# A change to a kernel

A Trainium2 kernel in raw Bass. Each change is traced through the code before it is run; then its result is given, and at the end why.

## The inputs

From the reference program:

~~~python
kernel_name = 'mk_conv_preact_d2_conv_nhwc256_r4_dc814e'
~~~

The reference program's inputs, by name, type and shape:

~~~text
x: float32 [32, 32, 32, 64]
L0_conv_q: float32 [2, 16]
L0_conv_Wk: float32 [64, 32]
L0_conv_Wv: float32 [64, 32]
L0_conv_Wmlp: float32 [32, 4]
L0_conv_alpha: float32 []
L0_conv_We: float32 [4, 3, 3, 64, 64]
L0_conv_be: float32 [4, 64]
L1_conv_t_in_w: float32 [256, 64]
L1_conv_t_conv_w: float32 [128, 4]
L1_conv_t_conv_b: float32 [128]
L1_conv_t_xproj_w: float32 [36, 128]
L1_conv_t_dt_w: float32 [128, 4]
L1_conv_t_dt_b: float32 [128]
L1_conv_t_A_log: float32 [128, 16]
L1_conv_t_D: float32 [128]
L1_conv_t_out_w: float32 [64, 128]
L1_conv_d_in_w: float32 [256, 64]
L1_conv_d_conv_w: float32 [128, 4]
L1_conv_d_conv_b: float32 [128]
L1_conv_d_xproj_w: float32 [36, 128]
L1_conv_d_dt_w: float32 [128, 4]
L1_conv_d_dt_b: float32 [128]
L1_conv_d_A_log: float32 [128, 16]
L1_conv_d_D: float32 [128]
L1_conv_d_out_w: float32 [64, 128]
~~~

## The kernel

This version passes the check below. Parts that the changes do not touch are left out, as marked.

~~~python
from contextlib import ExitStack
import concourse.bass as bass
from concourse import mybir
IMAGES, SIDE, CH = 32, 32, 64
HEADS, DIM_HEAD, EXPERTS, STEPS = 2, 16, 4, 3
PIX = SIDE * SIDE // 2
ROWS2 = SIDE // 2
INNER, STATES, TAPS = 128, 16, 4
SEQS = PIX // SIDE
UNITS = IMAGES * 4
MAIN, ANTI = 3 * 128, 3 * 64
PHASES = 2 * STEPS
PAD = TAPS - 1
WIDE = SIDE + PAD
def build(nc, x_in, wk, q, wvT, wmlp, alpha, we, be, mamba_w, out, mid_x, mid_n):
# ... lines 16 to 19 left out
    def sb(name, shape, dt=f32):
        return ctx.enter_context(nc.sbuf_tensor(name, shape, dt))
    def sem(name):
        return ctx.enter_context(nc.semaphore(name))
    with ctx:
# ... lines 25 to 83 left out
        with ExitStack() as setup_ctx:
# ... lines 85 to 111 left out
            def _(dve):
# ... lines 113 to 149 left out
                nc.vector.tensor_tensor(wk_sb[:], wk_sb[:], q_sb[:], ALU.mult).then_inc(dve_chain, 1)
# ... lines 151 to 153 left out
                for par in range(2):
                    rows = slice(64 * par, 64 * par + 64)
                    for n in range(HEADS):
                        at = 8 * par + 4 * n
# ... lines 158 to 165 left out
                for par in range(2):
                    rows = slice(64 * par, 64 * par + 64)
                    for n in range(HEADS):
                        at = 64 + 8 * par + 4 * n
# ... lines 170 to 205 left out
def stage1(nc, x_in, mid_x, norm_rows, c):
# ... lines 207 to 209 left out
    TEAM = 4
# ... lines 211 to 215 left out
    with ctx:
        def sb(name, shape, dt=f32):
            return ctx.enter_context(nc.sbuf_tensor(name, shape, dt))
        def sem(name):
            return ctx.enter_context(nc.semaphore(name))
        team, two = range(TEAM), range(2)
# ... lines 222 to 262 left out
        fresh_in = [sem(f"s1_fresh{g}") for g in two]
        x_loaded = [sem(f"s1_x_loaded{g}") for g in two]
        stored = [sem(f"s1_stored{g}") for g in two]
# ... lines 266 to 301 left out
        def ge(eng, s, value):
            if not isinstance(value, int) or value > 0:
                eng.wait_ge(s, value)
        def each_phase(eng, slot):
            for k in range(PHASES - 1):
                slot(0, k, False, True)
            with eng.Fori(0, BODIES - 1) as i:
                slot(i, PHASES - 1, True, True)
                for k in range(PHASES - 1):
                    slot(i + 1, k, True, True)
            slot(BODIES - 1, PHASES - 1, True, False)
        def norm_in_phase(i, k, before, after):
            if k == PHASES - 1:
                return (4 * i + 2, "in", 0) if after else None
            if k == 0:
                return (4 * i - 1 if before else 1, "in", 1)
            if k in (1, 2) and before:
                return (4 * i - 1 + k, "out", k - 1)
            return None
        def conv_taken(eng, i, k, a):
            if k < PHASES - 2:
                ge(eng, x_step, 16 * i + (4 * k + a + 1))
            else:
                ge(eng, x1_ready, 8 * i + (4 * (k - PHASES + 2) + a + 1))
        @block.sync
        def _(sp):
# ... lines 328 to 339 left out
            def turn(body):
                for g in two:
# ... lines 342 to 344 left out
            for g in two:
                fetch_fresh(0, g)
            sp.wait_ge(zeroed, ZEROS)
            for g in two:
                fetch(0, g)
            for g in two:
                sp.wait_ge(x_norm, g + 1)
                fetch_fresh(1, g)
            with sp.Fori(0, BODIES - 2) as i:
                for g in two:
# ... lines 355 to 358 left out
            for g in two:
                store(BODIES - 1, g)
            for g in two:
                sp.wait_ge(stored[g], 32 * TEAM * BODIES)
        @block.tensor
        def _(pe):
# ... lines 365 to 372 left out
            def score(i, k, a):
                g, t = k % 2, k // 2
                P = i * PHASES + k
                if a == 0:
                    ge(pe, parts_ready, P)
# ... lines 378 to 393 left out
            def modulation(P, a):
                pe.wait_ge(mod_w_ready, P + 1)
                ge(pe, padded_ready, 4 * P + a - 1)
                nc.tensor.matmul(p_modul[a % 2][:], mod_w[:, a, :], attn[:], start=True, stop=True).then_inc(modul_done, 1)
            def conv_main(i, k, a):
# ... lines 399 to 404 left out
                elif k:
                    conv_taken(pe, i, k - 1, a + 1)
                elif not isinstance(i, int) or i:
                    conv_taken(pe, i - 1, PHASES - 1, a + 1)
                for dx in range(3):
                    nc.tensor.matmul(bank[:], w_mixed[g][a][:, 0, dx, :], padded[g][a][:, :, dx:dx + SIDE],
                                     start=(dx == 0), stop=False)
            def conv_anti(i, k, a):
# ... lines 413 to 415 left out
                for dx in range(3):
                    mm = nc.tensor.matmul(bank[:], w_mixed[g][a][:, 1, dx, :], shifted[g][a][:, :, dx:dx + SIDE],
                                          start=False, stop=(dx == 2))
                mm.then_inc(conv_done, 1)
            def slot(i, k, before, after):
                norm = norm_in_phase(i, k, before, after)
                P = i * PHASES + k
                last = (i, k - 1) if k else (i - 1, PHASES - 1)
                runs_conv = k > 0 or before
                if runs_conv:
                    conv_main(*last, 0)
                score(i, k, TEAM - 1)
                swap(P)
                if norm:
                    group_mean(norm[0])
                if runs_conv:
                    conv_anti(*last, 0)
                total(P)
                if norm:
                    group_var(norm[0])
                if runs_conv:
                    conv_main(*last, 1)
                logits(P)
                modulation(P, 0)
                modulation(P, 1)
                if runs_conv:
                    conv_anti(*last, 1)
                    conv_main(*last, 2)
                modulation(P, 2)
                if runs_conv:
                    conv_anti(*last, 2)
                modulation(P, 3)
                if runs_conv:
                    conv_main(*last, 3)
                    conv_anti(*last, 3)
                if after:
                    for a in range(TEAM - 1):
                        score(*((i, k + 1) if k < PHASES - 1 else (i + 1, 0)), a)
# ... lines 454 to 459 left out
            each_phase(pe, slot)
# ... lines 461 to 468 left out
        def _(act):
# ... lines 470 to 479 left out
            def scale_experts(P, a):
                ge(act, w_ready, 4 * P + a - 1)
                b = a % 2
                nc.scalar.mul(mix0[b][:], c["we"][:, 0, :], wsel[:, a, 0:1]).then_inc(scaled, 1)
            def shift(P, g, a):
                ge(act, conv_done, 4 * (P - 2) + a + 1)
# ... lines 486 to 490 left out
            def slot(i, k, before, after):
                P, g = i * PHASES + k, k % 2
                norm = norm_in_phase(i, k, before, after)
                steps = 1 <= k <= PHASES - 2
                act.wait_ge(neg_top_ready, P + 1)
                ge(act, modul_done, 4 * P)
                nc.scalar.activation(attn[:], p_route[0:R, :], ACT.Exp, bias=neg_top[:],
                                     accum_out=parts[0:R, 1:2]).then_inc(exp_done, 1)
                if steps:
                    step_out(i, k - 1, 0)
                act.wait_ge(wexp_in, P + 1)
                nc.scalar.activation(prob[:], logit[:], ACT.Exp, scale=1.0 / 1.5).then_inc(wexp_done, 1)
                if norm:
                    group_root(norm[0])
                if steps:
                    step_out(i, k - 1, 1)
                act.wait_ge(wsel_ready, P + 1)
                scale_experts(P, 0)
                scale_experts(P, 1)
                if steps:
                    step_out(i, k - 1, 2)
                shift(P, g, 0)
                scale_experts(P, 2)
                shift(P, g, 1)
                if steps:
                    step_out(i, k - 1, 3)
                scale_experts(P, 3)
                shift(P, g, 2)
                shift(P, g, 3)
            group_root(0)
            act.wait_ge(zeroed, ZEROS)
            each_phase(act, slot)
# ... lines 523 to 525 left out
        def _(pool):
            for g in two:
                for a in team:
                    nc.gpsimd.memset(padded[g][a][:, :, 0:1], 0.0).then_inc(zeroed, 1)
                    nc.gpsimd.memset(padded[g][a][:, :, SIDE + 1:], 0.0).then_inc(zeroed, 1)
                    nc.gpsimd.memset(xn[g][a][:, :, 0:PAD], 0.0).then_inc(zeroed, 1)
        @block.vector
        def _(dve):
# ... lines 534 to 551 left out
            def norm_variance_in(n):
# ... lines 553 to 555 left out
                chain(nc.vector.tensor_tensor(gn[:, 2, :], gn[:, 1, :], gn[:, 1, :], ALU.mult))
# ... lines 557 to 560 left out
            def norm_apply(n, src, dst, finish):
                dve.wait_ge(gn_rs, n + 1)
                for src_r, dst_r in ((5, 8), (8, 9)):
                    chain(nc.vector.tensor_tensor(gn[:, 6, :], gn[:, src_r, :], gn[:, src_r, :], ALU.mult))
                    chain(nc.vector.tensor_tensor(gn[:, 6, :], gn[:, 6, :], gn[:, 3, :], ALU.mult))
                    chain(nc.vector.tensor_scalar(gn[:, 6, :], gn[:, 6, :], -0.5, 1.5, ALU.mult, ALU.add))
                    chain(nc.vector.tensor_tensor(gn[:, dst_r, :], gn[:, 6, :], gn[:, src_r, :], ALU.mult))
                for a in team:
                    to = dst[a][:] if finish is x_norm else dst[a][:, :, PAD:]
                    x = src[a][:] if finish is x_norm else src[a][:].rearrange("p (j w) -> p j w", w=SIDE)
                    o = nc.vector.tensor_scalar(to, x, gn[:, 0, a:a + 1], gn[:, 9, a:a + 1],
                                                ALU.subtract, ALU.mult)
# ... lines 573 to 587 left out
            def slot(i, k, before, after):
                g, t = k % 2, k // 2
                P = i * PHASES + k
                if k == PHASES - 1 and not isinstance(i, int):
# ... lines 592 to 594 left out
                elif k == PHASES - 1:
                    assert n_links[0] == LINKS, n_links[0]
                    n_links[0], n_links[1] = 0, (BODIES - 1) * LINKS + loop_start[0]
                norm = norm_in_phase(i, k, before, after)
# ... lines 599 to 605 left out
                elif k == 0 and before:
# ... lines 607 to 620 left out
                nc.vector.scalar_tensor_tensor(neg_top[:], top[0:R, :], -1.0, p_small[0:R, P_SWAP],
                                               ALU.mult, ALU.min).then_inc(neg_top_ready, 1)
                if 1 <= k <= 2 * (STEPS - 1):
                    chain(nc.vector.scalar_tensor_tensor(allowed[1 - g][:, :, 0:3], rank[:, :, 0:3], 0.5,
                                                         allowed[1 - g][:, :, 0:3], ALU.is_gt, ALU.mult))
                    chain(nc.vector.tensor_scalar(penalty[1 - g][:], allowed[1 - g][:], -1.0, 1e9, ALU.add, ALU.mult))
# ... lines 627 to 629 left out
                nc.vector.tensor_tensor_reduce(
                    out=scrap[:], in0=p_route[64:64 + R, :], in1=attn[:], scale=1.0, scalar=0.0,
                    op0=ALU.mult, op1=ALU.add, accum_out=parts[0:R, 0:1]).then_inc(parts_ready, 1)
                dve.wait_ge(sum_done, P + 1)
                chain(nc.vector.reciprocal(r[:], p_small[0:R, P_SUM][:, 1:2]))
                chain(nc.vector.tensor_tensor(ratio[:], p_small[0:R, P_SUM][:, 0:1], r[:], ALU.mult))
                nc.vector.tensor_scalar(ratios[:], c["pick"][:].rearrange("p a e -> p (a e)"), ratio[:], None, ALU.mult).then_inc(ratios_ready, 1)
                chain(nc.vector.tensor_scalar(kmap[:], r[:], float(PIX), c["gain"][0:R, 3:4], ALU.mult, ALU.mult))
                ge(dve, modul_done, 4 * P)
                nc.vector.tensor_scalar(mod_w[:].rearrange("p a c -> p (a c)"),
                                        c["spread"][:].rearrange("p a c -> p (a c)"), kmap[:], None,
                                        ALU.mult).then_inc(mod_w_ready, 1)
                if norm:
                    norm_variance(number)
                def modulate(a):
                    dve.wait_ge(modul_done, 4 * P + a + 1)
                    ge(dve, conv_done, 4 * (P - 2) + a + 1)
                    nc.vector.scalar_tensor_tensor(padded[g][a][:, :, 1:SIDE + 1],
                                                   p_modul[a % 2][:].rearrange("p (j w) -> p j w", j=ROWS2), 1.0,
                                                   xc[g][a][:].rearrange("p (j w) -> p j w", j=ROWS2),
                                                   ALU.add, ALU.mult).then_inc(padded_ready, 1)
                dve.wait_ge(logit_done, P + 1)
                chain(nc.vector.tensor_tensor(logit[:], p_small[:, P_LOGIT].rearrange("p (a e) -> p a e", e=EXPERTS),
                                              allowed[g][:], ALU.mult))
                chain(nc.vector.tensor_tensor(logit[:], logit[:], penalty[g][:], ALU.add))
                chain(nc.vector.reduce_max(col[:, 0, :], logit[:], X))
                def per_image(j):
                    return col[:, j, :].unsqueeze(2).broadcast_to([128, TEAM, EXPERTS])
# ... lines 658 to 662 left out
                chain(nc.vector.tensor_tensor(prob[:], prob[:], per_image(2), ALU.mult))
                w_e = prob[:].unsqueeze(3).broadcast_to([128, TEAM, EXPERTS, EXPERTS])
                w_j = prob[:].unsqueeze(2).broadcast_to([128, TEAM, EXPERTS, EXPERTS])
                nc.vector.tensor_tensor(above[:], w_j, w_e, ALU.is_gt)
                chain(nc.vector.tensor_tensor(equal[:], w_j, w_e, ALU.is_equal))
                chain(nc.vector.tensor_tensor(equal[:], equal[:],
                                              c["tie"][:].unsqueeze(1).broadcast_to([128, TEAM, EXPERTS, EXPERTS]), ALU.mult))
                chain(nc.vector.tensor_tensor(above[:], above[:], equal[:], ALU.add))
                chain(nc.vector.reduce_sum(rank[:], above[:], X))
                chain(nc.vector.scalar_tensor_tensor(chosen[:], rank[:], 1.5, prob[:], ALU.is_lt, ALU.mult))
# ... lines 673 to 675 left out
                ge(dve, w_ready, 4 * P)
                nc.vector.tensor_tensor(wsel[:], chosen[:], per_image(5), ALU.mult).then_inc(wsel_ready, 1)
                modulate(1)
                dve.wait_ge(wsel_ready, P + 1)
                chain(nc.vector.tensor_tensor(bias_e[:], wsel[:],
                                              c["be"][:].unsqueeze(1).broadcast_to([128, TEAM, EXPERTS]), ALU.mult))
# ... lines 682 to 684 left out
                def mix_first(a):
                    dve.wait_ge(scaled, 4 * P + a + 1)
                    nc.vector.scalar_tensor_tensor(mix0[a % 2][:], c["we"][:, 1, :], wsel[:, a, 1:2], mix0[a % 2][:],
                                                   ALU.mult, ALU.add).then_inc(mix_ready, 1)
                def mix_second(a):
                    dve.wait_ge(mix_ready, 8 * P + (1, 2, 5, 6)[a])
                    nc.vector.scalar_tensor_tensor(mix0[a % 2][:], c["we"][:, 2, :], wsel[:, a, 2:3], mix0[a % 2][:],
                                                   ALU.mult, ALU.add).then_inc(mix_ready, 1)
                def mix_last(a):
                    dve.wait_ge(mix_ready, 8 * P + (3, 4, 7, 8)[a])
                    ge(dve, conv_done, 4 * (P - 2) + a + 1)
                    nc.vector.scalar_tensor_tensor(w_mixed[g][a][:].rearrange("p m d c -> p (m d c)"), c["we"][:, 3, :],
                                                   wsel[:, a, 3:4], mix0[a % 2][:], ALU.mult, ALU.add).then_inc(w_ready, 1)
# ... lines 698 to 716 left out
            for g in two:
# ... lines 718 to 722 left out
            each_phase(dve, slot)
# ... lines 724 to 728 left out
def stage2(nc, mid_x, norm_rows, out, c):
    f32, bf16 = mybir.dt.float32, mybir.dt.bfloat16
    ACT, ALU = mybir.ActivationFunctionType, mybir.AluOpType
    ident, wi_rows, wi_cols, w_rows, w_cols, d_diag, wcb, wbc, wdt, wdtb, wa, wo = (
        c[k] for k in ("ident", "wi_rows", "wi_cols", "w_rows", "w_cols", "d_diag", "wcb", "wbc", "wdt", "wdtb", "wa", "wo"))
    N = STATES
    HALF = SIDE // 2
    ROWS, COLS = 0, 1
    BODIES = IMAGES - 2
    TURN = 5
    DEEP = 8
    LAG = 5
    AHEAD = 4
    CHUNK = 2
# ... lines 743 to 754 stand in the diff
            return ctx.enter_context(nc.sbuf_tensor(name, shape, dt))
        def ps(name):
            return ctx.enter_context(nc.psum_tensor(name, [128, 512], f32))
        def sem(name):
            return ctx.enter_context(nc.semaphore(name))
        norm_in = [sb(f"norm_in{h}", [128, SEQS * WIDE]) for h in range(2)]
        resid = sb("resid", [128, PIX])
        rows_out = sb("rows_out", [128, SIDE, ROWS2])
        cols_in = sb("cols_in", [128, SIDE, ROWS2 + 2])
        result = sb("result", [128, ROWS2, SIDE])
        two, four = range(2), range(4)
        gate = [sb(f"gate{n}", [128, PIX]) for n in four]
        xconv = [sb(f"xconv{b}", [128, PIX]) for b in two]
        soft = sb("soft", [128, PIX])
# ... lines 769 to 775 stand in the diff
        bc_scratch = [nc.dram_tensor(f"bc_scratch{b}", (STATES, 2, PIX), f32, kind="Internal").ap() for b in two]
        pool_drive = [sb(f"pool_drive{b}", [128, 2, PIX]) for b in two]
        read = sb("read", [128, DEEP, PIX])
        gated = [sb(f"gated{b}", [128, PIX]) for b in two]
        p_a, p_b = ps("p_a"), ps("p_b")
        p_dtx = ps("p_dtx")
        p_drive = ctx.enter_context(nc.psum_tensor("p_drive", [128, 4, 512], f32))
        p_y = ps("p_y")
        norm_loaded = [sem(f"norm_loaded{h}") for h in two]
        resid_loaded = sem("resid_loaded")
        out_stored = sem("out_stored")
        conv_done = sem("conv_done")
# ... lines 788 to 800 left out
        bc_loaded = [sem(f"bc_loaded{k}") for k in range(CHUNKS)]
# ... lines 802 to 804 left out
        drive_moved = sem("drive_moved")
        decay_done = sem("decay_done")
        drive_done = sem("drive_done")
        scan_done = sem("scan_done")
        read_done = sem("read_done")
# ... lines 810 to 813 left out
        cols_ready = sem("cols_ready")
        decay_zeroed = sem("decay_zeroed")
        def ge(eng, s, value):
            if not isinstance(value, int) or value > 0:
                eng.wait_ge(s, value)
        def gate_of(unit):
            m, half, image = unit
            if m == ROWS:
                return half + 2 * image if isinstance(image, int) and image < 2 else half + 2
            return half + 2 * (image - IMAGES + 2) if isinstance(image, int) and image >= IMAGES - 2 else half
        def each_unit(eng, slot):
            first = [(ROWS, v % 2, v // 2) for v in range(4)]
# ... lines 826 to 842 stand in the diff
            def spread_bc(i, unit, b):
                def at(per, more):
                    return per * unit + more if i is None else 4 * per * i + (per * unit + more)
                sp.wait_ge(rows_copied, at(1, 1))
                for j in two:
                    if j:
                        ge(sp, read_done, at(PAIRS, 1 - PAIRS))
                    sp.dma_start(bc_scratch[b][:, j, :], bc_rows[b][STATES * j:STATES * j + STATES, :]).then_inc(rows_stored, 16)
                sp.wait_ge(rows_stored, at(32, 32))
                for k in range(CHUNKS):
                    if k:
                        ge(sp, read_done, at(PAIRS, k + 1 - PAIRS))
                    part = bc_scratch[b][CHUNK * k:CHUNK * k + CHUNK].rearrange("s j n -> (s j n)")
                    sp.dma_start(bc_all[:, CHUNK * k:CHUNK * k + CHUNK, :, :].rearrange("p s j n -> p (s j n)"),
                                 part.partition_broadcast(128)).then_inc(bc_loaded[k], 16)
            def fetch_norm(image, before):
                for h in two:
                    ge(sp, z_done, before + h)
# ... lines 861 to 863 left out
            def store(image):
                sp.wait_ge(left, 4 * image + 6 if not isinstance(image, int) or image < IMAGES - 1 else UNITS)
# ... lines 866 to 886 left out
            for n in range(BODIES - 1, IMAGES):
                for v in range(4 if n == BODIES - 1 else 3):
                    if n < IMAGES - 1:
                        spread_bc(None, 4 * n + 5 + v, (v + 1) % 2)
                    if v == 2:
                        store(n)
                        if n < IMAGES - 1:
                            fetch_resid(n + 1)
            sp.wait_ge(out_stored, 16 * IMAGES)
        @block.tensor
        def _(pe):
            def rows_of(half):
                return norm_in[half][:].rearrange("p (q t) -> p q t", t=WIDE)
            def project_conv(u, unit):
                m, half, image = unit
                if m == ROWS:
                    pe.wait_ge(norm_loaded[half], 32 * image + 32)
                else:
                    pe.wait_ge(cols_ready, image + 1)
                ge(pe, left, u - 2)
                ge(pe, rows_copied, u)
                if m == ROWS:
                    for pair in two:
                        mm = nc.tensor.matmul(p_a[:], w_rows[:, pair, :],
                                              rows_of(half)[:, :, PAD - 2 * pair:PAD - 2 * pair + SIDE],
                                              start=(pair == 0), stop=(pair == 1))
                else:
                    for p, terms in ((0, ((0, 0), (1, 1), (2, 2))), (1, ((3, 0), (4, 1)))):
                        for n, shift in terms:
                            mm = nc.tensor.matmul(p_a[:, 256 * p:256 * p + 256], w_cols[:, n, :],
                                                  cols_in[:, HALF * half:HALF * half + HALF, 2 - shift:2 - shift + ROWS2],
                                                  start=(shift == 0), stop=((n, shift) == terms[-1]))
                mm.then_inc(conv_done, 1)
            def project_z(u, unit):
                m, half, _ = unit
                ge(pe, dt_ready, u)
                if m == ROWS:
                    nc.tensor.matmul(p_b[:], wi_rows[0:CH, INNER:], rows_of(half)[0:CH, :, PAD:],
                                     start=True, stop=True).then_inc(z_done, 1)
                else:
                    for p in two:
                        mm = nc.tensor.matmul(p_b[:, 256 * p:256 * p + 256], wi_cols[p][:, INNER:],
                                              cols_in[:, HALF * half:HALF * half + HALF, 2:], start=True, stop=True)
                    mm.then_inc(z_done, 1)
            def project_bc(u, b, unit):
                m = unit[0]
                pe.wait_ge(xconv_ready, u + 1)
                nc.tensor.matmul(p_a[0:2 * N, :], wbc[m][:], xconv[b][:],
                                 start=True, stop=True).then_inc(bc_done, 1)
            def project_dt(u, b, unit):
                m = unit[0]
                pe.wait_ge(xconv_ready, u + 1)
                pe.wait_ge(gate_ready, u + 1)
                nc.tensor.matmul(p_b[:], wdt[m][:], xconv[b][:], start=True, stop=True).then_inc(dtraw_done, 1)
            def sum_dt(u):
                pe.wait_ge(relu_done, u + 1)
                nc.tensor.matmul(p_b[:], ident[:], relu[:], start=True, stop=False)
                pe.wait_ge(soft_steps, 3 * u + 3)
                nc.tensor.matmul(p_b[:], ident[:], soft[:], start=False, stop=True).then_inc(dt_summed, 1)
            def add_skip(u, b, unit):
                ge(pe, gated_done, u)
                nc.tensor.matmul(p_y[:], d_diag[unit[0]][:], xconv[b][:], start=True, stop=False).then_inc(skip_added, 1)
            def add_state(u, b, s):
                pe.wait_ge(read_done, PAIRS * u + s // 2 + 1)
                nc.tensor.matmul(p_y[:], ident[:], read[:, s % DEEP, :], start=False, stop=(s == N - 1)).then_inc(y_added, 1)
            def project_out(u, b, unit, rows_used):
                m, half, _ = unit
                pe.wait_ge(rows_copied, rows_used)
                pe.wait_ge(gated_done, u + 1)
                if m == ROWS:
                    mm = nc.tensor.matmul(p_a[CH * half:CH * half + CH, :], wo[0][:], gated[b][:],
                                          start=True, stop=True)
                else:
                    pe.wait_ge(resid_loaded, 16 * unit[2] + 16)
                    nc.tensor.matmul(p_a[:, 0:256], ident[:],
                                     resid[:].rearrange("p (j w) -> p w j", w=SIDE)[:, HALF * half:HALF * half + HALF, :],
                                     start=True, stop=False)
                    by_parity = gated[b][:].rearrange("p (n r) -> p n r", r=2)
                    for p in two:
# ... lines 966 to 972 stand in the diff
                    if s >= LAG:
                        add_state(u, b, s - LAG)
                    elif before:
# ... lines 976 to 997 stand in the diff
            project_out(UNITS - 1, 1, (COLS, 1, IMAGES - 1), UNITS)
        @block.scalar
        def _(act):
            def in_order(bank, m):
                if m == ROWS:
                    return bank[:].rearrange("p (q t) -> p q t", t=SIDE)
                return bank[:].rearrange("p (r w j) -> p w j r", r=2, w=HALF)
            def same_shape(ap, m):
                if m == ROWS:
                    return ap.rearrange("p (q t) -> p q t", t=SIDE)
                return ap.rearrange("p (w j r) -> p w j r", w=HALF, r=2)
            def silus(u, b, unit):
                m = unit[0]
                act.wait_ge(conv_done, u + 1)
                ge(act, skip_added, u - 1)
                ge(act, dtx_ready, u - 1)
                nc.scalar.activation(same_shape(xconv[b][:], m), in_order(p_a, m), ACT.Silu,
                                     bias=wcb[m][:]).then_inc(xconv_ready, 1)
                act.wait_ge(z_done, u + 1)
                ge(act, gated_done, u - 3)
                nc.scalar.activation(same_shape(gate[gate_of(unit)][:], m), in_order(p_b, m), ACT.Silu).then_inc(gate_ready, 1)
            def exp_ln_tables():
                nc.scalar.preload_act_table_set("natural_log_exp_and_others")
            def copy_rows(u, b):
                ge(act, rows_stored, 32 * (u - 1))
                act.wait_ge(bc_done, u + 1)
                nc.scalar.copy(bc_rows[b][:], p_a[0:2 * STATES, :]).then_inc(rows_copied, 1)
            def copy_dt(u, b):
                act.wait_ge(dt_summed, u + 1)
                ge(act, decay_done, N * (u - 1))
                nc.scalar.copy(dt[b][:].rearrange("p q t -> p (q t)"), p_b[:]).then_inc(dt_ready, 1)
            def copy_dtx(u, b):
                act.wait_ge(dtx_ready, u + 1)
                ge(act, drive_done, len(BY_DVE) * u)
                nc.scalar.copy(p_dtx[:], dtx[b][:]).then_inc(dtx_copied, 1)
            def soft_step(u, m, k):
                if k == 0:
                    act.wait_ge(dtraw_done, u + 1)
                    ge(act, dt_summed, u)
                    nc.scalar.activation(soft[:], p_b[:], ACT.Abs, bias=wdtb[m][:]).then_inc(soft_steps, 1)
                    nc.scalar.activation(relu[:], p_b[:], ACT.Relu, bias=wdtb[m][:]).then_inc(relu_done, 1)
                elif k == 1:
                    act.wait_ge(soft_steps, 3 * u + 1)
                    nc.scalar.activation(soft[:], soft[:], ACT.Exp, scale=-1.0).then_inc(soft_steps, 1)
                else:
                    act.wait_ge(soft_steps, 3 * u + 2)
                    nc.scalar.activation(soft[:], soft[:], ACT.Ln, bias=1.0).then_inc(soft_steps, 1)
            def leave_rows(u, b, unit):
                _, half, image = unit
                rows = slice(CH * half, CH * half + CH)
                act.wait_ge(proj_done, u + 1)
                ge(act, cols_ready, image)
                nc.scalar.copy(rows_out[rows, :, :].rearrange("p w j -> p j w"),
                               p_a[rows, :].rearrange("p (j w) -> p j w", w=SIDE)).then_inc(left, 1)
            def leave_cols(u, unit):
                _, half, image = unit
                act.wait_ge(proj_done, u + 1)
                ge(act, out_stored, 16 * image)
                cols = slice(HALF * half, HALF * half + HALF)
                nc.scalar.copy(result[:, :, cols].rearrange("p j w -> p w j"),
                               p_a[:, 0:256].rearrange("p (w j) -> p w j", w=HALF)).then_inc(left, 1)
            def hold_rows(rows_unit, cols_unit):
                act.wait_ge(left, rows_unit + 1)
                if cols_unit is not None:
                    act.wait_ge(z_done, cols_unit + 1)
                nc.scalar.copy(cols_in[:, :, 2:], rows_out[:]).then_inc(cols_ready, 1)
# ... lines 1064 to 1078 stand in the diff
                    elif after:
                        decay(u + 1, 1 - b, after[0], s + AHEAD - N)
                    if s + MOVE_LEAD in BY_POOL:
                        move_drive(u, s + MOVE_LEAD)
                    elif s + MOVE_LEAD - N in BY_POOL and after:
                        move_drive(u + 1, s + MOVE_LEAD - N)
                    if s == AT["hold_rows"] and unit[:2] == (COLS, 1) and not (isinstance(u, int) and u == UNITS - 1):
                        hold_rows(u - 2, u)
                    if s == AT["hold_rows"] and isinstance(u, int) and u == 3:
                        hold_rows(1, None)
                    if s == AT["leave"] and before:
                        if before[0] == ROWS:
# ... lines 1091 to 1118 stand in the diff
            leave_cols(UNITS - 1, (COLS, 1, IMAGES - 1))
        @block.gpsimd
        def _(pool):
# ... lines 1122 to 1128 stand in the diff
                pool.wait_ge(dt_ready, u + 1)
                ge(pool, dtx_copied, u - 1)
                nc.gpsimd.tensor_tensor(dtx[b][:], dt[b][:].rearrange("p q t -> p (q t)"), xconv[b][:],
                                        ALU.mult).then_inc(dtx_ready, 1)
            def make_drive(u, b, s):
                n = BY_POOL.index(s)
                pool.wait_ge(bc_loaded[s // CHUNK], 16 * u + 16)
                if n == 0:
                    pool.wait_ge(dtx_ready, u + 1)
# ... lines 1138 to 1144 stand in the diff
                    elif s + POOL_LEAD - N in BY_POOL and after:
                        make_drive(u + 1, 1 - b, s + POOL_LEAD - N)
                    if s % 2:
                        read_states(u, b, s - 1)
# ... lines 1149 to 1197 stand in the diff
    import numpy as np
    import concourse.bacc as bacc
    from concourse import mybir as mb
    from concourse.bass_utils import run_bass_kernel_spmd as run
    f32 = mb.dt.float32
    nc = bacc.Bacc("TRN2", target_bir_lowering=False, num_devices=1)
    arrays = {}
    def give(name, a):
        a = np.ascontiguousarray(a)
        arrays[name] = a
        return nc.dram_tensor(name, a.shape, f32, kind="ExternalInput").ap()
    def both(a):
        return np.concatenate([a, a], axis=0)
# ... lines 1211 to 1247 left out
~~~

## The check

Each version is built for the chip and then run in the instruction-level simulator with its race detector on. The run must end, and the outputs must be finite and agree with the reference within bounds. A version can fail by a data race, a semaphore race, a deadlock, NaN or inf, wrong values, a read of memory that it has not written, or a refusal by the build. The simulator fills memory that was never written with NaN and refuses most reads of bytes that still belong to an earlier tile. The race detector takes semaphore waits and drains, with what follows from them, as order. Queue order serves between TensorE's matmuls and transposes, except in the row-tile case below; on another engine it does not order a compute instruction's write after an earlier compute instruction's read, whatever the distance. It also counts as data races, when nothing orders them, two engines on one PSUM bank and 32-partition quadrant, reads included; two matmuls from different row tiles of one tiling mode into one bank and quadrant; and two Pool instructions in which different Q7 cores both read or both write the same 16 partitions, the cores being counted from each operand's start partition. A wait on an engine's compute instruction covers its earlier compute instructions. Most reads of SBUF or PSUM bytes last written under another tensor's name are refused, padding included.

## Change 1, to the kernel above

~~~diff
--- before.py
+++ after.py
@@ -743,12 +743,12 @@
     CHUNKS = N // CHUNK
     PAIRS = N // 2
     BY_POOL = (0, 8)
-    BY_DVE = tuple(s for s in range(N) if s - s % 2 not in BY_POOL)
-    POOL_LEAD = 4
+    BY_DVE = tuple(p for p in range(PAIRS) if 2 * p not in BY_POOL)
+    POOL_LEAD = 6
     MOVE_LEAD = 2
-    AT = dict(gated=5, project_out=8, leave=10, hold_rows=1,
-              project_in=0, project_z=1, silus=2, project_bc=3, project_dt=3, copy_rows=4, soft=4,
-              sum_dt=7, copy_dt=8, dtx=9, copy_dtx=14)
+    AT = dict(project_out=7, leave=8, hold_rows=1,
+              project_in=9, project_z=10, silus=11, project_bc=12, project_dt=12, copy_rows=13, soft=13,
+              sum_dt=0, copy_dt=1, dtx=5, copy_dtx=15)
     ctx = ExitStack()
     with ctx:
         def sb(name, shape, dt=f32):
@@ -769,7 +769,7 @@
         relu = sb("relu", [128, PIX])
         dt = [sb(f"dt{b}", [128, SEQS, SIDE]) for b in two]
         dtx = [sb(f"dtx{b}", [128, PIX]) for b in two]
-        decays = [sb(f"decays{b}", [128, PIX]) for b in range(DEEP)]
+        decays = sb("decays", [128, DEEP, PIX])
         state = sb("state", [128, DEEP, PIX])
         bc_rows = [sb(f"bc_rows{b}", [2 * STATES, PIX]) for b in two]
         bc_all = sb("bc_all", [128, STATES, 2, PIX])
@@ -826,17 +826,18 @@
             last = [(COLS, v % 2, IMAGES - 2 + v // 2) for v in range(4)]
             def around(i):
                 return [(ROWS, 1, i + 1), (COLS, 0, i), (COLS, 1, i), (ROWS, 0, i + 2), (ROWS, 1, i + 2),
-                        (COLS, 0, i + 1)]
+                        (COLS, 0, i + 1), (COLS, 1, i + 1)]
+            opening = first + [(COLS, 0, 0), (COLS, 1, 0)]
             for v in range(4):
-                slot(v, v % 2, first[v - 1] if v else None, first[v], (first + [(COLS, 0, 0)])[v + 1])
+                slot(v, v % 2, opening[v - 1] if v else None, *opening[v:v + 3])
             with eng.Fori(0, BODIES // TURN) as i:
                 for r in range(TURN):
                     units = around(TURN * i + r)
                     for v in range(4):
-                        slot(4 * TURN * i + (4 + 4 * r + v), v % 2, units[v], units[v + 1], units[v + 2])
+                        slot(4 * TURN * i + (4 + 4 * r + v), v % 2, *units[v:v + 4])
             for v in range(4):
-                slot(UNITS - 4 + v, v % 2, last[v - 1] if v else (ROWS, 1, IMAGES - 1), last[v],
-                     last[v + 1] if v < 3 else None)
+                slot(UNITS - 4 + v, v % 2, last[v - 1] if v else (ROWS, 1, IMAGES - 1),
+                     *(last + [None, None])[v:v + 3])
         block = ctx.enter_context(nc.Block())
         @block.sync
         def _(sp):
@@ -966,7 +967,7 @@
                         mm = nc.tensor.matmul(p_a[CH * p:CH * p + CH, 0:256], wo[1][:], by_parity[:, :, p],
                                               start=False, stop=True)
                 mm.then_inc(proj_done, 1)
-            def slot(u, b, before, unit, after):
+            def slot(u, b, before, unit, after, later):
                 for s in range(N):
                     if s == LAG:
                         add_skip(u, b, unit)
@@ -976,22 +977,24 @@
                         add_state(u - 1, 1 - b, N - LAG + s)
                     if s == AT["project_out"] and before:
                         project_out(u - 1, 1 - b, before, u + 2 if after else UNITS)
-                    if s == AT["project_in"] and after:
-                        project_conv(u + 1, after)
-                    if s == AT["project_z"] and after:
-                        project_z(u + 1, after)
-                    if s == AT["project_bc"] and after:
-                        project_bc(u + 1, 1 - b, after)
-                    if s == AT["project_dt"] and after:
-                        project_dt(u + 1, 1 - b, after)
+                    if s == AT["project_in"] and later:
+                        project_conv(u + 2, later)
+                    if s == AT["project_z"] and later:
+                        project_z(u + 2, later)
+                    if s == AT["project_bc"] and later:
+                        project_bc(u + 2, b, later)
+                    if s == AT["project_dt"] and later:
+                        project_dt(u + 2, b, later)
                     if s == AT["sum_dt"] and after:
                         sum_dt(u + 1)
             pe.wait_ge(padded, 3)
-            project_conv(0, (ROWS, 0, 0))
-            project_z(0, (ROWS, 0, 0))
-            project_bc(0, 0, (ROWS, 0, 0))
-            project_dt(0, 0, (ROWS, 0, 0))
-            sum_dt(0)
+            for h in two:
+                project_conv(h, (ROWS, h, 0))
+                project_z(h, (ROWS, h, 0))
+                project_bc(h, h, (ROWS, h, 0))
+                project_dt(h, h, (ROWS, h, 0))
+                if h == 0:
+                    sum_dt(0)
             each_unit(pe, slot)
             for s in range(N - LAG, N):
                 add_state(UNITS - 1, 1, s)
@@ -1064,15 +1067,15 @@
             def decay(u, b, m, s):
                 if s == 0:
                     act.wait_ge(dt_ready, u + 1)
-                ge(act, scan_done, N * u + s + 1 - DEEP)
-                nc.scalar.activation(decays[s % DEEP][:].rearrange("p (q t) -> p q t", t=SIDE)[:, :, 1:],
+                ge(act, scan_done, PAIRS * u + s // 2 + 1 - DEEP // 2)
+                nc.scalar.activation(decays[:, s % DEEP, :].rearrange("p (q t) -> p q t", t=SIDE)[:, :, 1:],
                                      dt[b][:, :, 1:], ACT.Exp, scale=wa[m][:, s:s + 1]).then_inc(decay_done, 1)
             def move_drive(u, s):
                 n = BY_POOL.index(s)
                 act.wait_ge(pool_drive_done, len(BY_POOL) * u + n + 1)
-                ge(act, scan_done, N * u + s - 2)
+                ge(act, scan_done, PAIRS * u + s // 2 - 1)
                 nc.scalar.copy(p_drive[:, s % 4:s % 4 + 2, :], pool_drive[n][:]).then_inc(drive_moved, 1)
-            def slot(u, b, before, unit, after):
+            def slot(u, b, before, unit, after, later):
                 for s in range(N):
                     if s + AHEAD < N:
                         decay(u, b, unit[0], s + AHEAD)
@@ -1091,28 +1094,28 @@
                             leave_rows(u - 1, 1 - b, before)
                         else:
                             leave_cols(u - 1, before)
-                    if s == AT["silus"] and after:
-                        silus(u + 1, 1 - b, after)
+                    if s == AT["silus"] and later:
+                        silus(u + 2, b, later)
                         exp_ln_tables()
-                    if s == AT["copy_rows"] and after:
-                        copy_rows(u + 1, 1 - b)
-                    if AT["soft"] <= s < AT["soft"] + 3 and after:
-                        soft_step(u + 1, after[0], s - AT["soft"])
+                    if s == AT["copy_rows"] and later:
+                        copy_rows(u + 2, b)
+                    if AT["soft"] <= s < AT["soft"] + 3 and later:
+                        soft_step(u + 2, later[0], s - AT["soft"])
                     if s == AT["copy_dt"] and after:
                         copy_dt(u + 1, 1 - b)
                     if s == AT["copy_dtx"] and after:
                         copy_dtx(u + 1, 1 - b)
             act.wait_ge(decay_zeroed, DEEP)
-            silus(0, 0, (ROWS, 0, 0))
-            exp_ln_tables()
-            copy_rows(0, 0)
-            for k in range(3):
-                soft_step(0, ROWS, k)
-            copy_dt(0, 0)
-            copy_dtx(0, 0)
-            for s in BY_POOL:
-                if s < MOVE_LEAD:
-                    move_drive(0, s)
+            for h in two:
+                silus(h, h, (ROWS, h, 0))
+                exp_ln_tables()
+                copy_rows(h, h)
+                for k in range(3):
+                    soft_step(h, ROWS, k)
+                if h == 0:
+                    copy_dt(0, 0)
+                    copy_dtx(0, 0)
+            move_drive(0, 0)
             for s in range(AHEAD):
                 decay(0, 0, ROWS, s)
             each_unit(act, slot)
@@ -1122,7 +1125,7 @@
             def read_states(u, b, s):
                 pool.wait_ge(bc_loaded[s // CHUNK], 16 * u + 16)
                 ge(pool, y_added, N * u + s + 2 - DEEP)
-                pool.wait_ge(scan_done, N * u + s + 2)
+                pool.wait_ge(scan_done, PAIRS * u + s // 2 + 1)
                 nc.gpsimd.tensor_tensor(read[:, s % DEEP:s % DEEP + 2, :], state[:, s % DEEP:s % DEEP + 2, :],
                                         bc_all[:, s:s + 2, 1, :], ALU.mult).then_inc(read_done, 1)
             def make_dtx(u, b):
@@ -1138,7 +1141,7 @@
                 ge(pool, drive_moved, len(BY_POOL) * (u - 1) + n + 1)
                 nc.gpsimd.tensor_tensor(pool_drive[n][:], dtx[b][:].unsqueeze(1).broadcast_to([128, 2, PIX]),
                                         bc_all[:, s:s + 2, 0, :], ALU.mult).then_inc(pool_drive_done, 1)
-            def slot(u, b, before, unit, after):
+            def slot(u, b, before, unit, after, later):
                 for s in range(N):
                     if s + POOL_LEAD in BY_POOL:
                         make_drive(u, b, s + POOL_LEAD)
@@ -1149,49 +1152,51 @@
                     if s == AT["dtx"] and after:
                         make_dtx(u + 1, 1 - b)
             make_dtx(0, 0)
-            for s in BY_POOL:
-                if s < POOL_LEAD:
-                    make_drive(0, 0, s)
+            make_drive(0, 0, 0)
             each_unit(pool, slot)
         @block.vector
         def _(dve):
-            def make_drive(u, b, s):
-                if s not in BY_DVE:
-                    return
-                if s == BY_DVE[0]:
+            def make_drives(u, p):
+                if p == BY_DVE[0]:
                     dve.wait_ge(dtx_copied, u + 1)
-                dve.wait_ge(bc_loaded[s // CHUNK], 16 * u + 16)
-                ge(dve, scan_done, N * u + s - 3)
-                nc.vector.tensor_tensor(p_drive[:, s % 4, :], bc_all[:, s, 0, :], p_dtx[:], ALU.mult).then_inc(drive_done, 1)
-            def scan(u, s):
-                dve.wait_ge(decay_done, N * u + s + 1)
-                if s not in BY_DVE:
-                    dve.wait_ge(drive_moved, len(BY_POOL) * u + BY_POOL.index(s - s % 2) + 1)
+                dve.wait_ge(bc_loaded[p], 16 * u + 16)
+                ge(dve, scan_done, PAIRS * u + p - 1)
+                nc.vector.tensor_tensor(p_drive[:, 2 * (p % 2):2 * (p % 2) + 2, :], bc_all[:, 2 * p:2 * p + 2, 0, :],
+                                        p_dtx[:].unsqueeze(1).broadcast_to([128, 2, PIX]), ALU.mult).then_inc(drive_done, 1)
+            def scan_pair(u, p):
+                dve.wait_ge(decay_done, N * u + 2 * p + 2)
+                if p in BY_DVE:
+                    dve.wait_ge(drive_done, len(BY_DVE) * u + BY_DVE.index(p) + 1)
                 else:
-                    dve.wait_ge(drive_done, len(BY_DVE) * u + BY_DVE.index(s) + 1)
-                ge(dve, read_done, PAIRS * u + s // 2 + 1 - DEEP // 2)
-                nc.vector.tensor_tensor_scan(state[:, s % DEEP, :], decays[s % DEEP][:], p_drive[:, s % 4, :], 0.0,
+                    dve.wait_ge(drive_moved, len(BY_POOL) * u + BY_POOL.index(2 * p) + 1)
+                ge(dve, read_done, PAIRS * u + p + 1 - DEEP // 2)
+                at = 2 * p % DEEP
+                nc.vector.tensor_tensor_scan(state[:, at:at + 2, :].rearrange("p s n -> p (s n)"),
+                                             decays[:, at:at + 2, :].rearrange("p s n -> p (s n)"),
+                                             p_drive[:, 2 * (p % 2):2 * (p % 2) + 2, :].rearrange("p s n -> p (s n)"), 0.0,
                                              ALU.mult, ALU.add).then_inc(scan_done, 1)
             def apply_gate(u, b, unit):
                 dve.wait_ge(y_added, N * u + N)
                 dve.wait_ge(gate_ready, u + 1)
                 ge(dve, proj_done, u - 1)
                 nc.vector.tensor_tensor(gated[b][:], gate[gate_of(unit)][:], p_y[:], ALU.mult).then_inc(gated_done, 1)
-            def slot(u, b, before, unit, after):
-                for s in range(N):
-                    if s + 1 < N:
-                        make_drive(u, b, s + 1)
-                    elif after:
-                        make_drive(u + 1, 1 - b, 0)
-                    scan(u, s)
-                    if s == AT["gated"] and before:
+            def slot(u, b, before, unit, after, later):
+                for half in two:
+                    p = 4 * half
+                    scan_pair(u, p)
+                    make_drives(u, p + 1)
+                    make_drives(u, p + 2)
+                    scan_pair(u, p + 1)
+                    if half == 0 and before:
                         apply_gate(u - 1, 1 - b, before)
+                    scan_pair(u, p + 2)
+                    make_drives(u, p + 3)
+                    scan_pair(u, p + 3)
             for h in two:
                 nc.vector.memset(norm_in[h][:], 0.0).then_inc(padded, 1)
             nc.vector.memset(cols_in[:], 0.0).then_inc(padded, 1)
             for s in range(DEEP):
-                nc.vector.memset(decays[s][:], 0.0).then_inc(decay_zeroed, 1)
-            make_drive(0, 0, 0)
+                nc.vector.memset(decays[:, s, :], 0.0).then_inc(decay_zeroed, 1)
             each_unit(dve, slot)
             apply_gate(UNITS - 1, 1, (COLS, 1, IMAGES - 1))
 def kernel(**inputs):
~~~

### Trace

1. Hunks in order.
- Constants: `BY_DVE` becomes pair indices (1,2,3,5,6,7); `POOL_LEAD` 6; `AT` moves the projections, silus, copy_rows and soft to s=9..15, while `hold_rows=1` is kept.
- `decays` becomes one tensor [128, 8, 512].
- `each_unit`: `slot` gains `later`.
- PE: `project_*` now run for u+2 under `later`; the prologue covers units 0 and 1.
- ACT: `scan_done` waits are counted in pairs; silus, copy_rows and soft run for u+2; prologue for two units.
- Pool: `scan_done` in pairs; `later` argument; one `make_drive(0, 0, 0)` up front.
- DVE: paired `make_drives` and `scan_pair` over p_drive, decays and state; slot rewritten; memset of `decays[:, s, :]`.

2. Pair scan. p takes 0..7, state slots `at = 2 * p % DEEP`: 0,2,4,6,0,... p_drive banks are 0-1 for even p and 2-3 for odd p. Does one scan over 1024 elements carry state across the join? Column t=0 of every 32-long sequence is zeroed by the memset, and decay writes only `[:, :, 1:]`, so each sequence starts from its drive. Inputs are one SBUF tensor and one PSUM tensor; output is SBUF. The PSUM page allows one PSUM tensor input to VectorE, and this has one. `make_drives` also has one (p_dtx).

3. p_drive reuse. `make_drives(u, p)` waits `scan_done >= 8u + p - 1`, so pair p-2, the last user of those banks, is scanned. `move_drive` waits `8u + s//2 - 1`: s=8 gives 8u+3, so pair 2 is done. For s=0 in slot u+1 it is 8u+7, pair 6. ACT on banks 0-1 then meets DVE only on banks 2-3. Decay: s=8, u=0 waits 8//2+1-4 = 1, so pair 0 is scanned before slot 0 is overwritten. All three counts hold.

4. Prologue. PE `project_conv(1)` waits `rows_copied` 1, given by `copy_rows(0, 0)`. `project_z(1)` waits `dt_ready` 1, given by `copy_dt(0, 0)`. ACT `copy_dtx(0, 0)` waits `dtx_ready` 1 from Pool `make_dtx(0, 0)`. Then `silus(1)`, `copy_rows(1)` and `soft_step(1)`, whose k=0 waits `dt_summed` 1, follow. No cycle.

5. Buffers two units ahead. `silus(u+2, b)` overwrites xconv[b] still used by unit u: it waits `skip_added >= u+1` and `dtx_ready >= u+1`, so both readers of unit u are finished, and the dt and bc projections of u precede them. Gates run with period 4 along the unit order (0,1,2,3,0,1,...), and the wait `gated_done >= u' - 3` with u'=u+2 is u-1, so unit u-2 has been gated. soft and relu wait `dt_summed >= u+2`. These hold.

6. p_a hand-over. In slot u, `project_out(u-1)` at s=7 waits `rows_copied >= u+2`, given by `copy_rows(u+1)` in slot u-1 at s=13. `project_conv(u+2)` at s=9 waits `left >= u`, given by the leave at s=8. The leave of unit u-1 makes exactly u. The bank order is consistent.

7. The other wait in `project_conv` is for columns: `pe.wait_ge(cols_ready, image + 1)`. When is the first column unit projected? `opening` is R0(0), R1(0), R0(1), R1(1), C0(0), C1(0). Slot 2 gets `opening[2:5]`, so later = (COLS, 0, 0). At s=9 of slot 2, PE reaches `project_conv(4, (COLS, 0, 0))` and waits `cols_ready >= 1`.

8. Who raises `cols_ready` to 1? The printed increment is in `hold_rows`: `nc.scalar.copy(cols_in[:, :, 2:], rows_out[:]).then_inc(cols_ready, 1)`. Its first call is guarded by `if s == AT["hold_rows"] and isinstance(u, int) and u == 3: hold_rows(1, None)`. That line is untouched and `hold_rows` stays 1. The other guard needs `unit[:2] == (COLS, 1)`, first at u=5. So the first increment is on ACT in slot 3 at s=1.

9. Can ACT reach slot 3? In slot 2 at s=11 the changed line `if s == AT["silus"] and later: silus(u + 2, b, later)` calls `silus(4, ...)`, which begins with `act.wait_ge(conv_done, u + 1)`, that is 5. `conv_done` is raised once per `project_conv`: units 0 and 1 in the prologue, 2 in slot 0, 3 in slot 1, four in all. The fifth is `project_conv(4)`, behind the wait of step 7. ACT instructions are a strict FIFO, so the copy of slot 3 cannot overtake. PE waits for ACT slot 3, and ACT waits for PE slot 2: a closed cycle.

10. Was this order sound before? Formerly `project_conv(4)` sat in slot 3 at s=0 and `silus(4)` at s=2, with the hold at s=1 between them. The change moved both sides a unit earlier and left the first hold. In the steady part the hold for image 1 is at u=5, s=1, and `project_conv(8)` is in slot 6 at s=9, so only the opening is caught.

11. Could SP free it? SP's left-out lines are unseen, but the printed DMA increments in stage 2 go to other semaphores, and `cols_in` gets its data only by the ACT copy. Does anything fail earlier, in slots 0 and 1? `project_conv(2)` waits `norm_loaded[0] >= 64`; the position of that fetch on SP is left out, and a problem there would also be a stall. `copy_rows(2, 0)` waits `rows_stored` 32, so bc_rows[0] has been stored. `copy_dt(u+1)` waits `decay_done >= 16u`. `copy_dtx(1)` waits `drive_done >= 6`, matching six DVE pairs per unit. No race shows up in them.

12. Weighing: the paired scan and its semaphore counts are coherent, and the buffer reuse two units ahead is guarded. The stall in slot 2 is certain on every schedule, since it rests only on queue order and counts: PE at `cols_ready >= 1`, ACT at `conv_done >= 5`. The forecast is a deadlock in stage 2 before the first column unit.

Verdict before the run: it deadlocks (chance of passing: 3 in 100).

### Result

The version deadlocked.

~~~text
DeadlockException: Deadlock detected!
simulate(): machine quiescent with 5 timeline(s) still parked — deadlock:
  Core 0: PE waits for ACT, ACT waits for PE.
  The program has branches, so an instruction said to be still to come may never run.
  Core 0: PE is stuck at I-5020 (EventSemaphore, just before kernel.py:917): cols_ready (Sem188) is 0 and must be >= 1. ACT I-7242 (TensorCopy, kernel.py:1066) would add 1, but comes 24 instructions after I-7205, where ACT is stuck; 6 more instructions would add to it.
  Core 0: ACT is stuck at I-7205 (EventSemaphore, just before kernel.py:1017): conv_done (Sem154) is 4 and must be >= 5. PE I-5025 (Matmult, kernel.py:917) would add 1, but comes 5 instructions after I-5020, where PE is stuck; 23 more instructions would add to it.
  Core 0: SP is stuck at I-4486 (DMACopy, kernel.py:857): read_done (Sem183) is 22 and must be >= 23. PL I-9768 (TensorTensor, kernel.py:1129) would add 1, but comes 1 instruction after I-9767, where PL is stuck; 201 more instructions would add to it.
  Core 0: PL is stuck at I-9767 (EventSemaphore, just before kernel.py:1129): y_added (Sem184) is 37 and must be >= 38. PE I-5027 (Matmult, kernel.py:952) would add 1, but comes 6 instructions after I-5020, where PE is stuck; 410 more instructions would add to it.
  Core 0: DVE is stuck at I-11886 (EventSemaphore, just before kernel.py:1174): decay_done (Sem180) is 48 and must be >= 50. ACT I-7213 (Activation, kernel.py:1071) would add 1, but comes 7 instructions after I-7205, where ACT is stuck; 399 more instructions would add to it.
~~~

## Trying a fix

Steps 7 to 9 found this fault. PE parks on `cols_ready` 0, needing 1; ACT parks on `conv_done` 4, needing 5. The hold must precede `silus`. The printed tail repeats the slip: slot 124 projects unit 126, image 31, but its hold waits for slot 125.

~~~diff
--- before.py
+++ after.py
@@ -747,5 +747,5 @@
     POOL_LEAD = 6
     MOVE_LEAD = 2
-    AT = dict(project_out=7, leave=8, hold_rows=1,
+    AT = dict(project_out=7, leave=8, hold_rows=9,
               project_in=9, project_z=10, silus=11, project_bc=12, project_dt=12, copy_rows=13, soft=13,
               sum_dt=0, copy_dt=1, dtx=5, copy_dtx=15)
@@ -1086,7 +1086,7 @@
                     elif s + MOVE_LEAD - N in BY_POOL and after:
                         move_drive(u + 1, s + MOVE_LEAD - N)
-                    if s == AT["hold_rows"] and unit[:2] == (COLS, 1) and not (isinstance(u, int) and u == UNITS - 1):
-                        hold_rows(u - 2, u)
-                    if s == AT["hold_rows"] and isinstance(u, int) and u == 3:
+                    if s == AT["hold_rows"] and unit[:2] == (COLS, 0) and not (isinstance(u, int) and u == UNITS - 2):
+                        hold_rows(u - 1, u + 1)
+                    if s == AT["hold_rows"] and isinstance(u, int) and u == 2:
                         hold_rows(1, None)
                     if s == AT["leave"] and before:
~~~

Each hold now follows the leave at s=8 and precedes `silus` at s=11. Slot 2 supplies image 0 and slot 124 supplies image 31. Every later hold still waits for both row halves and for `z_done` of the second column unit, projected one slot earlier, so `cols_in` is free. The remaining risk is the left-out SP loop, whose norm fetches may come too late for projections two units ahead. The counts elsewhere appear consistent, so a pass is likelier than not. Chance of passing: 80 in 100.

The patched version passed the check.

The pass confirms that both ends are freed, and the patched version was not run on a chip. The patch cures the fault: the first and last holds now precede the `silus` that waits for PE, and no wait is added. It keeps the projections two units ahead, but also moves the loop's holds, which were not caught in the cycle. No run reached slot 124 without the patch, so that the old hold would have deadlocked there rests on the printed code.

## Why change 1 failed

The rule comes from the code: two queues deadlock when each waits for an instruction that stands later in the other. The Trainium skill's page on debugging hangs lists unsatisfiable semaphore waits as a cause, so a chip would hang too. Before the change, ACT met the first hold at s=1 of slot 3, ahead of `silus(4)` at s=2, so it could release PE before waiting for it.

The trace in hindsight. Steps 7 to 9 decided it, and they hold.

Step 10 is false where it says "so only the opening is caught". The end is caught too: unit 126, (COLS, 0, 31), is projected in slot 124 at s=9 and needs `cols_ready` 32, while its hold stood in slot 125 at s=1. The patched version does not have this fault.

Step 11 left open the place of the norm fetch on SP, which rests on left-out lines. Since `conv_done` reached 4, units 2 and 3 were projected, so that wait was met, and the patched version ran to its end.

To carry over. When a software pipeline moves its consumers earlier, recompute the slot of every producer those consumers wait for, the special cases of the first and the last units as well as the loop body, and check whether the producer's own queue stops first on the consumer.
